# A change to a kernel

A Trainium2 kernel in raw Bass. Each change is traced through the code before it is run; then its result is given, and at the end why.

## The inputs

From the reference program:

~~~python
kernel_name = 'mk_seq_preln_d1_jaxref_r4_531247'
_drawn_inputs = setup_inputs
def setup_inputs(seed: int=0):
    np.random.seed(seed)
    _w = jnp.asarray
    def _L0_attn_setup():
        import jax, jax.numpy as jnp
        import numpy as np
        D_MODEL = 256
        NHEAD = 16
        HEAD_DIM = D_MODEL // NHEAD
        key = jax.random.key(seed)
        ks = jax.random.split(key, 5)
        s = 1.0 / np.sqrt(D_MODEL)
        x = jax.random.normal(ks[0], (4, 512, D_MODEL), dtype=jnp.float32)
        W_qkv = jax.random.uniform(ks[1], (D_MODEL, 3 * D_MODEL), jnp.float32, -s, s)
        b_qkv = jax.random.uniform(ks[2], (3 * D_MODEL,), jnp.float32, -s, s)
        W_out = jax.random.uniform(ks[3], (D_MODEL, D_MODEL), jnp.float32, -s, s)
        b_out = jax.random.uniform(ks[4], (D_MODEL,), jnp.float32, -s, s)
        return {'x': x, 'W_qkv': W_qkv, 'b_qkv': b_qkv, 'W_out': W_out, 'b_out': b_out}
    _L0_attn_in = _L0_attn_setup()
    def _L0_ffn_setup():
        import jax, jax.numpy as jnp
        import numpy as np
        B, L, D, H, E, TOP_K = (4, 512, 256, 1024, 8, 2)
        LN_EPS = 1e-05
        key = jax.random.key(seed)
        ks = jax.random.split(key, 8)
        x = jax.random.normal(ks[0], (B, L, D), dtype=jnp.float32)
        gate_w = jax.random.normal(ks[1], (D, E), dtype=jnp.float32) / np.sqrt(D)
        w1 = jax.random.normal(ks[2], (E, D, H), dtype=jnp.float32) / np.sqrt(D)
        b1 = jnp.zeros((E, H), dtype=jnp.float32)
        w2 = jax.random.normal(ks[3], (E, H, D), dtype=jnp.float32) / np.sqrt(H)
        b2 = jnp.zeros((E, D), dtype=jnp.float32)
        gamma = jnp.ones((D,), dtype=jnp.float32)
        beta = jnp.zeros((D,), dtype=jnp.float32)
        return {'x': x, 'gate_w': gate_w, 'w1': w1, 'b1': b1, 'w2': w2, 'b2': b2, 'gamma': gamma, 'beta': beta}
    _L0_ffn_in = _L0_ffn_setup()
    _d = {'L0_attn_x': _L0_attn_in['x'], 'L0_attn_W_qkv': _L0_attn_in['W_qkv'], 'L0_attn_b_qkv': _L0_attn_in['b_qkv'], 'L0_attn_W_out': _L0_attn_in['W_out'], 'L0_attn_b_out': _L0_attn_in['b_out'], 'L0_ffn_gate_w': _L0_ffn_in['gate_w'], 'L0_ffn_w1': _L0_ffn_in['w1'], 'L0_ffn_b1': _L0_ffn_in['b1'], 'L0_ffn_w2': _L0_ffn_in['w2'], 'L0_ffn_b2': _L0_ffn_in['b2'], 'L0_ffn_gamma': _L0_ffn_in['gamma'], 'L0_ffn_beta': _L0_ffn_in['beta']}
    _x0 = _d['L0_attn_x']
    _d['L0_attn_x'] = jax.random.normal(jax.random.fold_in(jax.random.key(seed), 1), (8, 512, 256), dtype=_x0.dtype)
    del _x0
    return _d
def setup_inputs(seed=0):
    import zlib
    import numpy as np
    out = dict(_drawn_inputs(seed))
    spreads = {'L0_ffn_b1': (0.0, 0.314),
     'L0_ffn_b2': (0.0, 0.1),
     'L0_ffn_gamma': (1.0, 0.2),
     'L0_ffn_beta': (0.0, 0.1)}
    factors = {}
    for name, (base, spread) in spreads.items():
        noise = np.random.default_rng([zlib.crc32(name.encode()), seed]).standard_normal(out[name].shape)
        drawn = base * np.exp(spread * noise) if base else spread * noise
        out[name] = jnp.asarray(drawn.astype(out[name].dtype))
    for name, factor in factors.items():
        out[name] = (out[name] * factor).astype(out[name].dtype)
    return out
~~~

## The kernel

This version passes the check below. Parts that the changes do not touch are left out, as marked.

~~~python
import math
from contextlib import ExitStack
import concourse.bass as bass
import concourse.mybir as mybir
ALU = mybir.AluOpType
ACT = mybir.ActivationFunctionType
AX = mybir.AxisListType
F32 = mybir.dt.float32
F16 = mybir.dt.float16
BF16 = mybir.dt.bfloat16
I32 = mybir.dt.int32
P = 128
# ... lines 13 to 16 left out
        self.base, self.at, self.end = base, start, end
    def take(self, words, dt=F32, **dims):
        a, self.at = self.at, self.at + words
# ... lines 20 to 29 left out
        self.engine, self.past = engine, {}
    def wait_ge(self, sem, value):
        if value > self.past.get(sem, 0):
            self.past[sem] = value
            self.engine.wait_ge(sem, value)
class Steps:
    def __init__(self, sem):
        self.sem, self.count = sem, 0
# ... lines 38 to 41 left out
def build(nc, t):
    B, T, D = t["L0_attn_x"].shape
    E, _, F = t["L0_ffn_w1"].shape
# ... lines 45 to 56 left out
    TILE = 256
    TC = TILE // P
    TILES = N * TOPK // TILE + E - 1
    SC = TILES * TC
# ... lines 61 to 72 left out
    PARTS = []
# ... lines 74 to 77 left out
    PART_OF = [i for i, (_, n, _) in enumerate(PARTS) for _ in range(n)]
    LAST_PART = len(PARTS) - 1
    ctx = ExitStack()
    with ctx:
        sems = {}
        def sem(name):
            if name not in sems:
                sems[name] = ctx.enter_context(nc.semaphore(name))
            return sems[name]
# ... lines 87 to 124 left out
        slot_token = [keep.take(n * TC + LOCAL, I32) for _, n, _ in PARTS]
        b1_now = [keep.take(FC) for _ in range(2)]
        share = keep.take(TC * E, c=TC, e=E)
        weight = [keep.take(TC) for _ in range(2)]
        weight_u = [keep.take(TC) for _ in range(2)]
# ... lines 130 to 162 left out
        moments = a2.take(TT * 6, t=TT, s=6)
        mean_var = a2.take(TT * 2, t=TT, s=2)
        newton = [a2.take(2 * TT, n=2, t=TT) for _ in range(3)]
        shift = a2.take(2 * TT, n=2, t=TT)
        one_more = a2.take(TT)
        logit = a2.take(TT * E, t=TT, e=E)
        g1, g2 = a2.take(TT * E, t=TT, e=E), a2.take(TT * E, t=TT, e=E)
        first, second, gap, one, share_1 = (a2.take(TT) for _ in range(5))
        choice = a2.take(TT * TOPK * E, t=TT, k=TOPK, e=E)
        orders = a2.take(TT * TOPK, t=TT, k=TOPK)
        chosen = a2.take(TT * E // 2, BF16, t=TT, e=E)
        before = a2.take(TT * E, t=TT, e=E)
        by_choice = a2.take(TT * TOPK * E, t=TT, k=TOPK, e=E)
        rank, chunk, row_base, slot_at = (a2.take(TT * TOPK, dt, t=TT, k=TOPK) for dt in (F32, I32, F32, F32))
        slot_index = [a2.take(TT * TOPK, I32, t=TT, k=TOPK) for _ in range(2)]
        counts = a2.take((TT + 1) * E)
        shares = a2.take(TT * E, t=TT, e=E)
        a1 = Area(weights, MIDDLE.start * EW, MIDDLE.stop * EW)
        x_in = [a1.take(TT * D, t=TT, d=D) for _ in range(4)]
        x_norm = [a1.take(TT * D, t=TT, d=D) for _ in range(2)]
        x_T = [a1.take(KC * T, k=KC, t=T) for _ in range(2)]
        w_qkv = a1.take(KC * 3 * D, k=KC, n=3 * D)
        b_qk = a1.take(2 * KC)
        b_v = a1.take(D)
        qk_full = [a1.take(T) for _ in range(2)]
        qk_part = [a1.take(2 * T // 2, F16, s=2, t=T) for _ in range(2 * KC)]
        v_out = a1.take(2 * TT * D, t=TT, h=H, d=2 * HD)
        moments_1 = [a1.take(2 * TT * 6, t=2 * TT, s=6) for _ in range(2)]
        mean_var_1 = [a1.take(2 * TT * 2, t=2 * TT, s=2) for _ in range(2)]
        newton_1 = [[a1.take(2 * TT) for _ in range(4)] for _ in range(2)]
        a3 = Area(arena, W_AT, W_END)
        y = [a3.take(TC * D, c=TC, d=D) for _ in range(2)]
        left, tiles_int, first_chunk, source_chunk = (a3.take(E, dt) for dt in (F32, I32, I32, I32))
        tiles_e, ends, starts, ones_e, newly = (a3.take(E) for _ in range(5))
        ended = a3.take(max(n for _, n, _ in PARTS) * E, j=max(n for _, n, _ in PARTS), e=E)
        table = a3.take(2 * E * LOCAL, I32, e=E, c=2 * LOCAL)
        a4 = Area(arena, HEAD, STACKS_END)
        gathered = [a4.take(TC * ROW, c=TC, d=ROW) for _ in range(3)]
        assert a4.at <= HEAD + 2 * 2 * (HQ * T // 2)
        xt_high = [a4.take(KC * TILE // 2, F16, k=KC, s=TILE) for _ in range(2)]
        xt_low = [a4.take(KC * TILE // 2, F16, k=KC, s=TILE) for _ in range(2)]
        h_32 = [a4.take(2 * TILE, c=2, s=TILE) for _ in range(2)]
        a5 = Area(arena, STACKS_END, STACKS_END + HG * PT_LEN)
        h_high = a5.take(FC * TILE // 2, F16, c=FC, s=TILE)
        h_low = a5.take(FC * TILE // 2, F16, c=FC, s=TILE)
        b2_all = a5.take(E * D)
        weighed_b2 = [a5.take(TC * D, c=TC, d=D) for _ in range(2)]
        w_sb = weights[:, :].rearrange("p (e w) -> p e w", e=E)
        w_16 = weights[:, :].bitcast(F16).rearrange("p (e m k s w) -> p e m k s w", e=E, m=2, k=2, s=2)
        matrices = [(e_, m_) for e_ in [*range(E - LATE, E), *range(E - LATE)] for m_ in range(2)]
        pieces = [(e_, m_, k_) for e_ in range(E) for m_ in range(2) for k_ in range(2)]
        late_pieces = pieces[4 * (E - LATE):4 * (E - LATE) + LENT]
        splits = late_pieces + [piece for piece in pieces if piece not in late_pieces]
        W_SPLITS = len(splits)
        raw_buffer, raw_count, raw_before, loaded = [], [], [], ([], [])
        for i in range(W_SPLITS):
            s_ = 0 if i < LENT else i % 2
            raw_buffer.append(s_)
            raw_before.append(loaded[s_][-1] if loaded[s_] else None)
            loaded[s_].append(i)
            raw_count.append(len(loaded[s_]))
        def parts_of(i):
            e_, m_, k_ = splits[i]
            return (w_high, w_low) if i < LENT else (w_16[:, e_, m_, k_, 0, :], w_16[:, e_, m_, k_, 1, :])
        UNIT = 48
        M_SLOTS = 5
        COMBOS = 5
        E_USES = [(j, ((h, 0, 0),)) if part == 0 else (j, ((h, 3, 0), (h, 1, P)))
                  for h in range(HQ) for part in range(2) for j in range(PAIR)]
        E_USES += [(j, ((0, 2, 0), (1, 2, 2 * P))) for j in range(PAIR)]
        W_ORDER = (0, 3, 1, 2)
        AHEAD = 2 * M_SLOTS + 2
        table_of = {}
        def at(tick, stage, n):
            table_of.setdefault(tick, []).append((stage, n))
        for u in range(UNITS):
            base = u * UNIT
            for i in range(COMBOS):
                at(base + (2, 11, 20, 30, 39)[i], "combo", (u, i))
            at(base + 18, "mask", (u, 0))
# ... lines 243 to 249 stand in the diff
            if u + 3 < UNITS:
                at(base - 4, "load_unit", u + 3)
            if u + 1 < UNITS:
                at(base + 54, "load_v", u + 1)
            after = base + UNIT
            for i, kt in enumerate(W_ORDER):
                at(after + (6, 16, 24, 34)[i], "weigh", (u, kt))
            at(after + 41, "copy_o", u)
            late = u >= UNITS - 2
            at(after + 51, "keep_o", u)
            at(after + (84 if late else 70), "move_o", u)
            at(after + (130 if late else 98), "invert", u)
            at(after + (136 if late else 104), "keep_inverse", u)
            at(after + (176 if late else 128 if u % NG else 158), "move_inverse", u)
            if u % 2 == 1:
                at(after + (216 if late else 156), "divide", divmod(u // 2, KC))
        for i in range(len(matrices) - EARLY):
# ... lines 267 to 273 stand in the diff
        for i, base in enumerate(split_ticks):
            at(base - 20, "load_raw", i)
            at(base, "high_weights", i)
            at(base + 9, "low_weights", i)
            if i < LENT:
                at(base + 15, "store_weights", i)
        for i in range(LENT):
            at(UNITS * UNIT - 4, "load_late", i)
        ranked_at = {}
# ... lines 283 to 289 stand in the diff
                at(base + 181 + 12 * half, "copy_out", (b, half))
                at(base + 193 + 12 * half, "add_out", (b, half))
            for tt in range(TT):
                at(base + 196 + 3 * tt + 9 * (tt // 2), "moments", (b, tt))
            at(base + 218, "variance", b)
            for step in range(13):
                at(base + 220 + 2 * step, "rsqrt", (b, step))
            at(base + 246, "shifts", b)
            for tt in range(TT):
                at(base + 263 + 4 * tt, "scale_rows", (b, tt))
                at(base + 279 + 4 * tt, "scale_sum", (b, tt))
            at(base + 288, "gamma", b)
            at(base + 300, "beta", b)
            at(base + 308, "acc_out", b)
            at(base + 326, "rows_out", b)
            for k in range(KC):
                at(base + 331 + 14 * k, "turn_x", (b, k))
                at(base + 336 + 14 * k, "copy_x", (b, k))
            at(base + 372, "gate", b)
            at(base + 377, "copy_gate", b)
            base += 48 if b < B - 2 else 0
            for step in range(11):
                at(base + 390 + 3 * step, "choose", (b, step))
            at(base + 423, "gate_gap", b)
            at(base + 425, "chosen", b)
            at(base + 443, "gap_exp", b)
            at(base + 457, "count", b)
            at(base + 463, "copy_count", b)
            for step in range(6):
                at(base + 461 + 3 * step, "gate_weights", (b, step))
                at(base + 478 + 3 * step, "rank", (b, step))
            at(base + 505, "shares_out", b)
            for tt in range(TT):
                at(base + 506 + 12 * tt, "place", (b, tt))
            ranked_at[b] = base + 496
        for i, (batches, n, first_tile) in enumerate(PARTS):
            base = max(ranked_at[batches - 1] + 16, 7 * NG * UNIT + 88)
            for step in range(12):
                at(base + 3 * step, "lay_out", (i, step))
            at(base + (8 if i == 0 else 56), "table", i)
            for e_ in range(E):
                at(base + (44 if i == 0 else 72) + 4 * e_, "lay_slots", (i, e_))
        over = UNITS * UNIT
        TILE_TICKS = 42
        at(over - 58, "gather", 0)
        at(over - 52, "gather", 1)
        at(over + 36, "b2", 0)
        for j in range(-1, TILES):
            base = over + 58 + TILE_TICKS * j
            if j + 1 < TILES:
                at(base, "turn", j + 1)
                at(base + 2, "bias", j + 1)
                at(base + 3, "turn_high", j + 1)
                at(base + 5, "turn_low", j + 1)
                for c2 in range(FC // 2):
                    at(base + 21 + 5 * c2, "hidden", (j + 1, c2))
                    at(base + 26 + 5 * c2, "gelu", (j + 1, c2))
                    at(base + 29 + 5 * c2, "split_hidden", (j + 1, c2))
                at(base + 46, "weigh_b2", j + 1)
            if j >= 0:
                for p in range(FC // 2):
                    at(base + 1 + 5 * p, "expert_out", (j, p))
                at(base + 25, "make_y", j)
                if j + 2 < TILES:
                    at(base + 8, "gather", j + 2)
                at(base + 31, "scatter", j)
        timetable = [(stage, n) for tick in sorted(table_of) for stage, n in table_of[tick]]
        place_of = {step: i for i, step in enumerate(timetable)}
        TURNS, O_BANK = (4, 5, 6), 7
        BANKS_A_UNIT = len(E_USES)
        TAKEN_BY = {"top_turn": "top_copy", "out_proj": "copy_out", "turn_x": "copy_x", "gate": "copy_gate",
                    "count": "copy_count"}
        uses, side, freed = [], {}, {"act_freed": 0, "exped": 0}
        for stage, n in timetable:
            if stage == "combo":
                for i in range(2):
                    freed["exped"] += 1
                    uses.append((("combo", n), ("combo", n), "exped", freed["exped"]))
            elif stage in TAKEN_BY:
                freed["act_freed"] += 1
# ... lines 370 to 421 left out
        def tensor(pe):
# ... lines 423 to 522 left out
            def first_top_turn():
                w.wait_ge(sem("top_split"), 1)
                w.wait_ge(sem("v_added"), 2 * B)
                turn_tops(banks[:, O_BANK, :]).then_inc(sem("first_top"), 1)
            def top_turn(u):
                w.wait_ge(sem("top_split"), u + 1)
# ... lines 529 to 577 left out
            def turn_tokens(j):
# ... lines 579 to 583 left out
                for k in range(KC):
                    for c in range(TC):
# ... lines 586 to 591 left out
            def hidden(j, c2):
                if c2 == 0:
                    w.wait_ge(sem("laid_out"), PART_OF[j] + 1)
# ... lines 595 to 612 left out
            def expert_out(j, pair):
# ... lines 614 to 620 left out
                for c in range(TC):
# ... lines 622 to 660 left out
        def scalar(act):
# ... lines 662 to 807 left out
            def weigh_b2(j):
                w.wait_ge(sem("laid_out"), PART_OF[j] + 1)
# ... lines 810 to 814 left out
                for c in range(TC):
# ... lines 816 to 866 left out
        def vector(v):
# ... lines 868 to 964 left out
            def find_scales():
# ... lines 966 to 971 left out
            def find_scales_2():
                w.wait_ge(sem("all_tops"), 1)
# ... lines 974 to 998 left out
            def maxima(u, slot):
                pair, out = max_banks(u, slot), top[u % 2]
                w.wait_ge(sem("scored"), max_use(u, slot) + 1)
                if u >= 2 and slot == 0:
                    w.wait_ge(sem("top_split"), u - 1)
# ... lines 1004 to 1017 left out
            def add_out(b, half):
                w.wait_ge(sem("with_bias"), b + 1)
# ... lines 1020 to 1148 left out
            def lay_out(i, step):
# ... lines 1150 to 1153 left out
                if step == 0:
# ... lines 1155 to 1161 left out
                    if i == LAST_PART:
                        own.mark(v.tensor_copy(slot_token[i], spare_row[:, 0:1].broadcast_to([P, n * TC + LOCAL])))
# ... lines 1164 to 1166 left out
                elif step == 2:
                    m = own.mark(v.tensor_scalar(tiles_int, left, float(TILE - 1 if i == LAST_PART else 0), None, ALU.add))
# ... lines 1169 to 1180 left out
                elif step == 8:
                    own.mark(v.tensor_scalar(first_chunk, starts, float(TC), None, ALU.mult))
                    own.mark(v.tensor_scalar(source_chunk, taken, float(TC), None, ALU.mult))
# ... lines 1184 to 1197 left out
            def lay_slots(i, e_):
                w.wait_ge(own.sem, laid_at[0])
                w.wait_ge(sem("table_in"), 16 * (i + 1))
                to = v.value_load(first_chunk[0:1, e_:e_ + 1], min_val=0, max_val=PARTS[i][1] * TC)
# ... lines 1202 to 1210 left out
            def stage_bias(j):
                if j >= 2:
                    w.wait_ge(sem("gelu"), FC // 2 * (j - 1))
                w.wait_ge(sem("laid_out"), PART_OF[j] + 1)
# ... lines 1215 to 1217 left out
            def turn_low(j):
# ... lines 1219 to 1225 left out
                m = own.mark(v.scalar_tensor_tensor(
                    share, iota_16[:, 0:E].unsqueeze(1).broadcast_to([P, TC, E]), tile_f[:, j:j + 1], g[:, :, D:ROW],
# ... lines 1228 to 1245 left out
            def make_y(j):
# ... lines 1247 to 1250 left out
                if j >= 2:
                    w.wait_ge(sem("added"), 32 * (j - 1))
                for c in range(TC):
# ... lines 1254 to 1274 left out
            for stage, n in timetable:
# ... lines 1276 to 1283 left out
                elif stage == "find_scales":
                    find_scales()
                elif stage == "find_scales_2":
                    find_scales_2()
# ... lines 1288 to 1324 left out
        def gpsimd(g):
            w = Once(g)
            own = Steps(sem("pool_steps"))
            own.mark(g.memset(ident, 0.0))
            own.mark(g.memset(ident_h, 0.0))
            own.mark(g.memset(mask_b, 0.0))
            own.mark(g.memset(ones_b, 1.0))
            m = own.mark(g.memset(upper_b, 1.0))
            w.wait_ge(own.sem, m)
            g.affine_select(out=ident, in_=ident, compare_op=ALU.not_equal, fill=1.0, base=0, pattern=[[-1, P]],
                            channel_multiplier=1)
            g.affine_select(out=ident_h, in_=ident_h, compare_op=ALU.not_equal, fill=1.0, base=0, pattern=[[-1, P]],
                            channel_multiplier=1)
            g.affine_select(out=mask_b, in_=mask_b, compare_op=ALU.is_ge, fill=NEG, base=0, pattern=[[-1, P]],
                            channel_multiplier=1)
            g.affine_select(out=upper_b, in_=upper_b, compare_op=ALU.is_gt, fill=0.0, base=0, pattern=[[1, P]],
                            channel_multiplier=-1)
            g.iota(b_out[:, 0:P].bitcast(I32), [[1, P]], base=0, channel_multiplier=0)
            g.iota(b_out[:, P:P + E].bitcast(I32), [[-1, E]], base=E, channel_multiplier=0)
            g.iota(spare_row, [[0, LOCAL]], base=N, channel_multiplier=1)
            g.iota(token_of, [[P, NT]], base=0, channel_multiplier=1).then_inc(sem("consts"), 1)
            w.wait_ge(sem("qk_own"), 1)
            g.partition_all_reduce(Q_ALL, Q_OWN, P, bass.bass_isa.ReduceOp.max).then_inc(sem("qk_all"), 1)
            for s in range(4):
                g.memset(k_st[s], float(2 ** SHIFT))
            g.memset(v_out[:, :, :, HD:2 * HD], 1.0).then_inc(sem("memory_set"), 1)
            def top_split(u):
                w.wait_ge(sem("maxed"), M_SLOTS * (u + 1))
                if u > 1:
                    w.wait_ge(sem("side_made"), side_made("top_turn", u - 1))
                elif u == 1:
                    w.wait_ge(sem("first_top"), 1)
                m = own.mark(g.tensor_scalar(top_small, top[u % 2], 2.0 ** -SHIFT, None, ALU.mult))
                w.wait_ge(own.sem, m)
                m = own.mark(g.tensor_copy(top_part[:, 0], top_small))
                w.wait_ge(own.sem, m)
                g.tensor_tensor(top_part[:, 1], top_small, top_part[:, 0], ALU.subtract).then_inc(sem("top_split"), 1)
            def divide(b, k):
                for half in range(2):
                    w.wait_ge(sem(f"inverse_moved{half}"), 16 * (KC * b + k + 1))
                    w.wait_ge(sem(f"o_moved{half}"), 32 * (KC * b + k + 1))
                g.tensor_tensor(o_inverse[k], o_dense[k], o_inverse[k], ALU.mult).then_inc(sem("o_divided"), 1)
            def place(b, tt):
                w.wait_ge(sem("slots_known"), b + 1)
                w.wait_ge(sem("spare_slots"), 16)
                for i, (batches, _, _) in enumerate(PARTS):
                    if b >= batches:
                        w.wait_ge(sem("table_in"), 16 * (i + 1))
                for k in range(TOPK):
                    g.indirect_dma_start(
                        slots_dram[:, :], bass.IndirectOffsetOnAxis(slot_index[b % 2][:, tt, k:k + 1], 0),
                        token_of[:, TT * b + tt:TT * b + tt + 1], None).then_inc(sem(f"placed{b % 2}"), 16)
            def mask(u, part):
                p = p_T[u % 2]
                if part < 2:
                    w.wait_ge(sem("exped"), exp_use(u, 4 * part + 4))
                    two = p[:, 2 * part:2 * part + 2, :]
                    areas = ((two[:, :, 0:P], [[0, 2], [1, P]]), (two[:, :, T:T + 2 * P], [[0, 2], [0, 2], [1, P]]))
                else:
                    w.wait_ge(sem("exped"), exp_use(u, BANKS_A_UNIT))
                    areas = ((p[:, :, 2 * T:2 * T + P], [[0, HG], [1, P]]),)
                for area, pattern in areas:
                    m = g.affine_select(out=area, in_=area, compare_op=ALU.is_ge, fill=0.0, base=0, pattern=pattern,
                                        channel_multiplier=-1)
                m.then_inc(sem("masked"), 1)
            def gather(j):
                batches = PARTS[PART_OF[j]][0]
                w.wait_ge(sem("laid_out"), PART_OF[j] + 1)
                w.wait_ge(sem("rows_out"), 16 * batches)
                w.wait_ge(sem("shares_out"), 16 * batches)
                if j >= 3:
                    w.wait_ge(sem("x_turned_2"), j - 2)
                    w.wait_ge(sem("weight"), j - 2)
                else:
                    w.wait_ge(sem("scored_T"), BANKS_A_UNIT * (UNITS - 2))
                for c in range(TC):
                    g.indirect_dma_start(
                        gathered[j % 3][:, c, :], None, rows_dram[:, :],
                        bass.IndirectOffsetOnAxis(slot_of(j, c), 0)).then_inc(sem(f"gathered{j % 3}"), 16)
            def slot_of(j, c):
                i = PART_OF[j]
                column = TC * (j - PARTS[i][2]) + c
                return slot_token[i][:, column:column + 1]
# ... lines 1408 to 1416 stand in the diff
            top_split(0)
            for stage, n in timetable:
                if stage == "mask":
                    mask(*n)
                elif stage == "top_split":
                    top_split(n)
                elif stage == "divide":
# ... lines 1424 to 1430 stand in the diff
                elif stage == "with_bias":
                    w.wait_ge(sem("x_again"), 16 * (n + 1))
                    w.wait_ge(sem("vectors_in"), 96)
                    g.tensor_tensor(x2, x2, over_tiles(b_out), ALU.add).then_inc(sem("with_bias"), 1)
                elif stage == "gamma" and n < B - 2:
                    w.wait_ge(sem("rows_scaled"), n + 1)
                    m = own.mark(g.tensor_tensor(rows, rows, over_tiles(gamma), ALU.mult))
                elif stage == "beta" and n < B - 2:
                    w.wait_ge(own.sem, m)
                    g.tensor_tensor(rows, rows, over_tiles(beta), ALU.add).then_inc(
                        sem("beta_added"), 1)
                elif stage == "gather":
                    gather(n)
                elif stage == "scatter":
                    scatter(n)
        def sync(sp):
            w = Once(sp)
            sp.dma_start(w_qkv, t["L0_attn_W_qkv"].rearrange("(k p) n -> p k n", p=P)).then_inc(sem("w_qkv_in"), 16)
            bias = t["L0_attn_b_qkv"]
            sp.dma_start(b_qk, bias[0:2 * D].rearrange("(c p) -> p c", p=P), allow_slow_non_contiguous=True).then_inc(
                sem("w_qkv_in"), 16)
            sp.dma_start(b_v, rows_of(bias[2 * D:3 * D])).then_inc(sem("w_qkv_in"), 16)
            w.wait_ge(sem("numbers"), 1)
            sp.dma_start(gamma, rows_of(t["L0_ffn_gamma"])).then_inc(sem("vectors_in"), 16)
            sp.dma_start(beta, rows_of(t["L0_ffn_beta"])).then_inc(sem("vectors_in"), 16)
            sp.dma_start(b_out, rows_of(t["L0_attn_b_out"])).then_inc(sem("vectors_in"), 16)
            sp.dma_start(w_out, t["L0_attn_W_out"].rearrange("(k p) n -> p k n", p=P)).then_inc(sem("vectors_in"), 16)
            sp.dma_start(gate_w, t["L0_ffn_gate_w"].rearrange("(k p) e -> p k e", p=P)).then_inc(sem("vectors_in"), 16)
            sp.dma_start(b1_sb, t["L0_ffn_b1"].rearrange("e (c p) -> p e c", p=P),
                         allow_slow_non_contiguous=True).then_inc(sem("vectors_in"), 16)
            sp.dma_start(slots_dram.rearrange("(e p c) o -> p e (c o)", e=E, p=P),
                         spare_row.unsqueeze(1).broadcast_to([P, E, LOCAL])).then_inc(sem("spare_slots"), 16)
            w.wait_ge(sem("rows_zero"), 1)
            sp.dma_start(rows_dram[N:N + P, 0:D], rows[:, 0, :]).then_inc(sem("spare_rows"), 16)
            sp.dma_start(rows_dram[N:N + P, D:ROW], rows[:, 1, 0:E]).then_inc(sem("spare_rows"), 16)
            for b in range(PARTS[0][0], B):
                sp.dma_start(rows_dram[b * T:(b + 1) * T, 0:D].rearrange("(t p) d -> p t d", p=P), rows).then_inc(
                    sem("spare_rows"), 16)
                sp.dma_start(rows_dram[b * T:(b + 1) * T, D:ROW].rearrange("(t p) e -> p t e", p=P),
                             rows[:, :, 0:E]).then_inc(sem("spare_rows"), 16)
            w.wait_ge(sem("spare_rows"), 32 * (B - PARTS[0][0] + 1))
            sp.dma_start(acc_dram[N:N + P, :], rows[:, 0, :]).then_inc(sem("spare_acc"), 16)
            def load_unit(u):
                b, g = divmod(u, NG)
                s = u % 4
                if u >= 4:
                    w.wait_ge(sem("scored_T"), BANKS_A_UNIT * (u - 3))
                w.wait_ge(sem("memory_set"), 1)
                w.wait_ge(sem(f"qk_store{g // 2}"), 48 * (b + 1))
                w.wait_ge(sem(f"qk_store{KC + g // 2}"), 48 * (b + 1))
                for j in range(PAIR):
                    here = slice(HALF_ROWS * j, HALF_ROWS * j + STACK)
                    for stack, which in ((q_st[s], 0), (k_st[s], 1)):
                        sp.dma_start(stack[here, :, :],
                                     qk_dram[which, b, g * HG + j:(g + 1) * HG:PAIR].rearrange("h s d t -> (s d) h t")
                                     ).then_inc(sem(f"qk_in{s}"), 16)
            def load_v(u):
                b, g = divmod(u, NG)
                if u >= 2:
                    w.wait_ge(sem("weighed"), TT * (u - 1))
                w.wait_ge(sem("v_store"), 16 * (b + 1))
                w.wait_ge(sem("tops"), 2 * LATE)
                sp.dma_start(v_one[u % 2].rearrange("p t h d -> p t (h d)"),
                             v_dram[b].rearrange("(t p) h d -> p t (h d)", p=P)[
                                 :, :, g * HG * 2 * HD:(g + 1) * HG * 2 * HD]).then_inc(sem(f"v_in{u % 2}"), 16)
            def keep_o(u):
                w.wait_ge(sem("o_copied"), u + 1)
                if u >= 2:
                    w.wait_ge(sem(f"o_moved{u % 2}"), 32 * (u // 2))
                sp.dma_start(o_dram[u % 2], o_raw).then_inc(sem("o_kept"), 16)
            def move_o(u):
                b, g = divmod(u, NG)
                k, half = divmod(g, 2)
                if b > 0:
                    w.wait_ge(sem("o_divided"), KC * (b - 1) + k + 1)
                w.wait_ge(sem("o_kept"), 16 * (u + 1))
                if u >= 2:
                    w.wait_ge(sem(f"inverse_kept{u % 2}"), 16 * (u // 2))
                heads = o_dram[u % 2].rearrange("(h s) t -> h s t", h=HG)
                sp.dma_start(o_dense[k][HG * HD * half:HG * HD * (half + 1), :], heads[:, 0:HD, :]).then_inc(
# ... lines 1511 to 1622 left out
            w.wait_ge(sem("added"), 16 * SC)
# ... lines 1624 to 1647 left out
~~~

## The check

Each version is built for the chip and then run in the instruction-level simulator with its race detector on. The run must end, and the outputs must be finite and agree with the reference within bounds. A version can fail by a data race, a semaphore race, a deadlock, NaN or inf, wrong values, a read of memory that it has not written, or a refusal by the build. The simulator fills memory that was never written with NaN and refuses most reads of bytes that still belong to an earlier tile.

## Change 1, to the kernel above

~~~diff
--- before.py
+++ after.py
@@ -243,7 +243,7 @@
             at(base + 36, "mask", (u, 1))
             at(base + 45, "mask", (u, 2))
             if u + 1 < UNITS:
-                at(base - 8, "top_split", u + 1)
+                at(base - 14, "top_split", u + 1)
                 at(base + 5, "top_turn", u + 1)
                 at(base + 10, "top_copy", u + 1)
                 at(base + 16, "top_in", u + 1)
@@ -267,7 +267,8 @@
             at(i * 36 + 30, "load_weights", i + EARLY)
             at(i * 36 + 90, "magnitude", i + EARLY)
         at(8 * 36 + 60, "find_scales", 0)
-        at(8 * 36 + 80, "find_scales_2", 0)
+        at(8 * 36 + 74, "all_tops", 0)
+        at(8 * 36 + 92, "find_scales_2", 0)
         split_ticks = [392 + 32 * i for i in range(LENT)]
         split_ticks += [base + tick for base in range(3 * NG * UNIT, 7 * NG * UNIT, NG * UNIT)
                         for tick in (66, 84, 114, 130, 146, 162, 178)][:W_SPLITS - LENT]
@@ -283,7 +284,7 @@
         for b in range(B):
             base = (b + 1) * NG * UNIT
             at(base + 142, "load_again", b)
-            at(base + 168, "with_bias", b)
+            at(base + 186, "with_bias", b)
             base += 78 if b == B - 1 else 8
             for half in range(2):
                 at(base + 175 + 12 * half, "out_proj", (b, half))
@@ -1408,9 +1409,9 @@
             def scatter(j):
                 w.wait_ge(sem("y_made"), j + 1)
                 w.wait_ge(sem("acc_out"), 16 * PARTS[PART_OF[j]][0])
+                if j > 0:
+                    w.wait_ge(sem("added"), 16 * TC * j)
                 for c in range(TC):
-                    if TC * j + c > 0:
-                        w.wait_ge(sem("added"), 16 * (TC * j + c))
                     g.indirect_dma_start(
                         acc_dram[:, :], bass.IndirectOffsetOnAxis(slot_of(j, c), 0),
                         y[j % 2][:, c, :], None, compute_op=ALU.add).then_inc(sem("added"), 16)
@@ -1424,7 +1425,7 @@
                     divide(*n)
                 elif stage == "place":
                     place(*n)
-                elif stage == "find_scales":
+                elif stage == "all_tops":
                     w.wait_ge(sem("own_tops"), 1)
                     g.partition_all_reduce(S_TOP[:, 0:5], S_TMP[:, 0:5], P, bass.bass_isa.ReduceOp.max).then_inc(
                         sem("all_tops"), 1)
~~~

### Trace

1. The diff, hunk by hunk.
 - Hunk 1: `top_split` of unit u+1 moves from base-8 to base-14. It touches `top`, `top_small`, `top_part`, and the semaphores `maxed`, `side_made` and `top_split`.
 - Hunk 2: a new stage `all_tops` at tick 288+74 = 362; `find_scales_2` moves from 368 to 380. It touches `S_TMP`, `S_TOP`, `own_tops` and `all_tops`.
 - Hunk 3: `with_bias` moves from +168 to +186. It touches `x2`, `b_out`, `x_again` and `with_bias`.
 - Hunk 4: `scatter` waits once per tile on `added` instead of before each chunk. It touches `acc_dram`, `y` and `slot_token`.
 - Hunk 5: the gpsimd all-reduce answers to `all_tops`, no longer to `find_scales`.

2. Hunk 1, data. `top_split(u)` waits `maxed` >= M_SLOTS*(u+1), so all 5 maxima of its unit are in. For u > 1 it also waits `side_made("top_turn", u - 1)`, so `top_part` has been read before it is rewritten; u = 1 uses `first_top`. The waits move with the body, so an earlier tick leaves no read or write uncovered.

3. Hunk 1, queue order. With b the base of unit u, mask(u-1, 1) sits at b-48+36 = b-12. Before, it preceded `top_split(u+1)` at b-8; now it follows it at b-14. Can the maxima of u+1 depend on that mask? The printed consumer of a finished `p_T` is `weigh` of u-1, whose first tick is b+6. `top_turn(u+1)` is at b+5 and needs the split, so in a working order TensorE scores those maxima before b+5. The maxima ticks are left out, but that bound comes from the passing order. The older unit's `weigh` calls, at b-42 to b-14, need masks at b-60 to b-51, ahead in the Pool queue. For u = 0 the tick is -14 and no mask exists yet. No cycle appears.

4. Hunks 2 and 5. Vector runs `find_scales` at 348 and, as the wait implies, raises `own_tops`. Pool at 362 waits `own_tops` >= 1, reduces `S_TMP[:, 0:5]` into `S_TOP[:, 0:5]`, and increments `all_tops`. Vector at 380 waits `all_tops` >= 1 in `find_scales_2`. The last `magnitude` before 348 comes from i = 7, at 252+90 = 342. The first `high_weights` is at 392, after 380. Pool items before 362 include mask(7,0) at 354; the next `top_split` is at 336+48-14 = 370, later. Each wait points to an earlier tick. The name `all_tops` is scheduled once with n = 0, and its handler does not use n. Whether other scratch overlaps `S_TMP` between 348 and 380 is in omitted lines.

5. Hunk 3. `load_again` is at +142 and `with_bias` at +186 waits `x_again` >= 16*(n+1) and `vectors_in` >= 96. The first `add_out` is at +8+193 = +201, or +271 for the last batch, and waits `with_bias` >= b+1. So 186 is still ahead of its consumer. The usual `divide` is at +156 and stays ahead of `with_bias`. For the last batch it is at +216, which was already after. This closes on the `with_bias` wait.

6. Hunk 4, semaphore arithmetic. TC = 2. Tile 0: neither chunk waits on `added`. Tile 1 waits for 32, tile 2 for 64. N = 8*512 = 4096 and TOPK = 2, so TILES = 8192/256 + 7 = 39 and the last tile, j = 38, waits for 1216. The final sync wait is 16*SC = 16*78 = 1248. Two DMAs in flight now share `added`, but can any threshold be met by partial counts of both? Every printed threshold is a multiple of 32. Tile j issues only after 32*j, so 32*j requires both chunks of each earlier tile in full. `make_y(j)` waits 32*(j-1), which covers tile j-2, the last user of `y[j % 2]`. The shared semaphore is sound.

7. Hunk 4, memory. Removed is the wait for 16*(TC*j+1) before chunk 1. Chunks 0 and 1 now both accumulate into `acc_dram` with nothing between their issues. The DMA page of the Trainium skill says that two DMAs from one engine are not ordered in their writes, and that an accumulating DMA beside another access of the same bytes needs the earlier one's semaphore. The question is whether their rows can coincide.

8. Real tokens: a tile serves one expert and a token picks two different experts, so real rows within a tile are distinct. Unfilled slots differ. `g.iota(spare_row, [[0, LOCAL]], base=N, channel_multiplier=1)` gives N+p in every column. `slots_dram` is prefilled from it, and the last part's `slot_token` is filled from `spare_row[:, 0:1].broadcast_to(...)`. Inside one chunk these rows are unique, since p differs. Between the chunks they are not: partition p of both names row N+p when both slots are unfilled.

9. Does this occur with these inputs? The 8192 assignments occupy U tiles of 256 across 8 experts. The final part rounds up through `float(TILE - 1 ...)`, and U is at most 39. If U < 39, a surplus tile exists with every slot spare. Chunk 0 then names rows 4096 to 4223 and chunk 1 names the same rows. If U = 39, spare slots total 39*256-8192 = 1792 over 8 partial tiles, an average of 224. Some tile then has more than 128 spare slots, so by counting some p is spare in both chunks. This holds whatever the order of slots inside a tile. The overlap is certain.

10. Could another wait order the pair? Between the two issues in `for c in range(TC)` stands nothing. `y_made` and `acc_out` are waited before both. Before the edit, chunk 1 of j = 38 waited for 16*77 = 1232; now both go out after 1216. Each reads and rewrites `acc_dram[N+p]`. The increments on `added` arrive too late to order them.

11. Would the values go wrong? Only rows from N on collide, and real token rows are not shared inside a tile. Consecutive tiles, which may share a token through two experts, stay ordered by `added` >= 32*j. A lost spare addition should not reach the output, so finite wrong values are not expected.

12. A counter-check: `place` issues unordered indirect scatters into `slots_dram`, and that passes. Those name distinct slots, so they do not show that equal rows would be tolerated. They do show that the detector does not object to every unordered scatter on this queue. It may judge by actual rows or by queue, and the printed lines do not settle which.

13. Weighing: hunks 1, 2, 3 and 5 keep their waits and a forward order. Hunk 4 removes the only ordering between two accumulating DMAs that certainly share spare rows of `acc_dram`. The forecast is a data race on `acc_dram[N + p]` between chunks 0 and 1 of a tile with spare slots in both. The doubt is whether the detector treats the same Pool queue as ordered.

Verdict before the run: it fails with a data race (chance of passing: 40 in 100).

### Result

The version failed with a data race.

~~~text
RaceCondition: Single-core race (core 0)
READ(out) without proper synchronization with prior op WRITE(out) that updates added to 720, but this READ only waited on added >= 704. Both are SDMA packets (numbered per (queue, engine) ring, over the whole run, in the order their producers registered them): prior is packet #158 on SWDGE queue 0 (qPoolDynamic) engine 0; current is packet #159 on SWDGE queue 0 (qPoolDynamic) engine 0: same ring (engine 0), but no packet from #158 up to (not including) #159 carries DMB, and a bit on the later packet itself orders nothing before it. Remedy: DMB on the earlier packet (or one between them) if the [cut]
Prior Instruction I-28060 :  PL DMACopy out=[dt.float32@out_set:[[256, 4224], [1, 256]]] in=[dt.float32@arena_set+17716:[[20440, 128], [1, 256]], dt.int32@arena_set+2218:[[20440, 128], [1, 1]], R[Pool_last_index_28058]] queue=qPoolDynamic mode=Copy oob_is_err=True cce_op=AluOpType.add single_packet=False ant_dge_precooked=False  update:S[added]+=16
Current Instruction I-28063 :  PL DMACopy out=[dt.float32@out_set:[[256, 4224], [1, 256]]] in=[dt.float32@arena_set+17972:[[20440, 128], [1, 256]], dt.int32@arena_set+2219:[[20440, 128], [1, 1]], R[Pool_last_index_28061]] queue=qPoolDynamic mode=Copy oob_is_err=True cce_op=AluOpType.add single_packet=False ant_dge_precooked=False  update:S[added]+=16
~~~

## Trying a fix

Step 10 found this fault. The prior DMA, I-28060, brings `added` to 720 = 16 * 45: tile 22, chunk 0. The current one, I-28063, is chunk 1, which waited only for 704 = 32 * 22. A wait for 16 * (TC * j + c) before chunk 1 is missing.

~~~diff
--- before.py
+++ after.py
@@ -1413,4 +1413,6 @@
                     w.wait_ge(sem("added"), 16 * TC * j)
                 for c in range(TC):
+                    if c > 0:
+                        w.wait_ge(sem("added"), 16 * (TC * j + c))
                     g.indirect_dma_start(
                         acc_dram[:, :], bass.IndirectOffsetOnAxis(slot_of(j, c), 0),
~~~

Chunk 1 of tile 22 now waits for 720, which only its own chunk 0 can complete after 704, so both accumulates are ordered. Every tile gets the same chain up to 1248, and no wait counts a later DMA, so no deadlock arises. The moved stages keep their waits. The remaining risk is a second fault hidden behind this one, likely in left-out uses of `S_TMP` or `x2`; it weighs little. Chance of passing: 91 in 100.

The patched version passed the check.

The run confirms that the missing wait was the fault. The patch cures it. With the hoisted wait kept, every tile waits as before the change, so hunk 4's overlap is given up. Tiles 0 to 21 drew no report without the inner wait, so they likely get more order than needed. The other hunks stay and passed together; none is proven alone. The patched version was not run on a chip.

## Why change 1 failed

Within one ring, a read after an earlier write is not ordered, and nothing is ordered across engines. An accumulate reads `out` before writing it, so only the wait on `added` before each chunk protected rows that both chunks name. The DMA page of the Trainium skill adds that an overlapping accumulate can lose an addition. The race exists on a chip. It likely spoils only rows from N on, and whether anything later reads them is not printed.

The trace in hindsight. The forecast was right. Steps 7 to 10 decided it: the removed wait, and the two cases of step 9, either of which forces one row N+p into both chunks. The failing run settles the doubt of steps 12 and 13: the same Pool ring is not taken as ordered, and the silence on tiles 0 to 21 suggests that actual rows are compared. Step 8's one expert per tile and step 9's all-spare surplus tile rest on left-out `lay_out` and `lay_slots` lines. Steps 3 and 4 lean on unseen maxima ticks and scratch; the patched version passed with those hunks in place. Step 11, on the values of the racing version, was not tested, because the check stopped at the race.

To carry over. When a wait between accumulating indirect scatters is merged into one per tile, check whether padding indices repeat across the chunks now left unordered, not only whether real indices are distinct and the semaphore counts are sound.
